# Styled, adapted attention block followed by a gated feed-forward layer

A Trainium2 kernel in raw Bass, and a series of changes to it. Each change is traced through the code, then its result is given.

The kernel runs 32 tiles of 128 tokens through attention, software-pipelined over `for i in range(T)` on five engines, and then 8 groups of 4 tiles through a gated feed-forward layer. fp32 operands are split into a high and a low part, and most products of split operands are formed from three matmuls. Eight PSUM banks (`pair` and B2 to B7) are reused by many steps, and SBUF regions are reused by closing an `ExitStack` and allocating again. The sync engine moves weights, per-head spreads and stores, while the GpSimd engine gathers rows and does elementwise work. Every order between engines comes from counting semaphores such as `A[...]` per tile and `S[...]` per group or chunk.

## The inputs

The reference program's inputs, by name, type and shape:

~~~text
x: float32 [128, 32, 512]
itok_B_0_15: int32 [128]
itok_B_3_7: int32 [128]
L0_cond_weights: float32 [16, 32, 32]
L0_attn_w_qkv: float32 [1536, 512]
L0_attn_q_ln_w: float32 [512]
L0_attn_q_ln_b: float32 [512]
L0_attn_k_ln_w: float32 [512]
L0_attn_k_ln_b: float32 [512]
L0_attn_w_out: float32 [512, 512]
L0_cond2_weight: float32 [8, 512, 512]
L0_ffn_gate_w: float32 [512, 8]
L0_ffn_up_w: float32 [512, 1024]
L0_ffn_down_w: float32 [1024, 512]
L0_ffn_fc1_w: float32 [512, 256]
L0_ffn_fc2_w: float32 [256, 512]
L0_ffn_expert_w: float32 [256, 256]
L0_ffn_ln_gamma: float32 [512]
L0_ffn_ln_beta: float32 [512]
~~~

## The kernel

This version passes the check below. Parts that the changes do not touch are left out, as marked.

~~~python
from contextlib import ExitStack
import numpy as np
import concourse.bass as bass
from concourse import mybir
F32 = mybir.dt.float32
F32R = mybir.dt.float32r
BF16 = mybir.dt.bfloat16
I32 = mybir.dt.int32
ALU = mybir.AluOpType
ACT = mybir.ActivationFunctionType
AX = mybir.AxisListType
P = 128
BATCHES, SEQ, DM = 128, 32, 512
TOKENS = BATCHES * SEQ
BPT = P // SEQ
TILES = TOKENS // P
KC = DM // P
HEADS, HD = 32, 16
HPC = P // HD
HG = HEADS // BPT
ROWS = 2
HPR = HPC // ROWS
RP = P // ROWS
VD = HD + 1
VW = BPT * VD
STYLES = 16
ADAPTERS = 8
SLOTS = (BATCHES + ADAPTERS * (BPT - 1)) // BPT
INNER = 1024
FC = INNER // P
LAT = 256
LC = LAT // P
EXPERTS = 8
GROUP = 4
GROUPS = TILES // GROUP
UP_CHUNKS = KC * INNER // DM
ROUTE_CHUNKS = KC
CHUNKS = UP_CHUNKS + ROUTE_CHUNKS + FC
CLIP = 8.0
SCALE = HD ** -0.5
EPS = 1e-5
MASKED = -1e30
ABSENT = 2.0 ** 17
C_BIAS = 0
C_IDENT = C_BIAS + HEADS * SEQ
C_WMASK = C_IDENT + P
C_ROW = C_WMASK + P
C_SLOT = C_ROW + P
C_VAL = C_SLOT + SLOTS * BPT
C_COL = C_VAL + SEQ
C_PMOD = C_COL + 1
C_POW = C_PMOD + 1
C_SIZE = C_POW + 2
# ... lines 54 to 78 left out
def program(nc, x, style_ids, adapter_ids, style_w, wqkv, wo, qk_ln, w2, w_up, w_down, fc1t, expert,
            fc2, gate, ffn_ln, consts, out):
    x1_rows = nc.dram_tensor("x1_rows", [TOKENS, DM], F32, kind="Internal").ap()
    y_rows = nc.dram_tensor("y_rows", [TOKENS, DM], F32, kind="Internal").ap()
    route_rows = nc.dram_tensor("route_rows", [P, KC, DM], F32, kind="Internal").ap()
    ffn_parts = [nc.dram_tensor(f"ffn_{n}", [CHUNKS, P, DM], F32, kind="Internal").ap() for n in ("high", "low")]
    top = ExitStack()
    def tiles_in(stack):
        def sb(name, shape, dt=F32):
            return stack.enter_context(nc.sbuf_tensor(name, shape, dt))
        return sb
    sb = tiles_in(top)
    def psum(name, shape, dt=F32):
        return top.enter_context(nc.psum_tensor(name, shape, dt))
    def sem(name):
        return top.enter_context(nc.semaphore(name))
# ... lines 95 to 106 left out
    gate_hl = sb("gate_hl", [P, KC, 2, EXPERTS], F32R)
    early = ExitStack()
    esb = tiles_in(early)
    fc1_sb = esb("fc1_sb", [P, LC, DM])
    fc2_sb = esb("fc2_sb", [P, LC, DM])
    latT = esb("latT", [P, LC, DM])
    ex_sb = esb("ex_sb", [P, LC, LAT])
    early.close()
    loaded = ExitStack()
    w2t = tiles_in(loaded)("w2t", [P, KC, DM])
    loaded.close()
    w2_lo = sb("w2_lo", [P, KC, DM], F32R)
    w2_hi = sb("w2_hi", [P, KC, DM], F32R)
    xgT_hi = sb("xgT_hi", [P, DM], F32R)
    xgT_lo = sb("xgT_lo", [P, DM], F32R)
    xg = [sb(f"xg{i}", [P, DM]) for i in range(2)]
    ys = [sb(f"ys{i}", [P, DM]) for i in range(2)]
    XR, VR = 8, 5
    att = ExitStack()
    asb = tiles_in(att)
    wqkv_hi = asb("wqkv_hi", [P, 3, KC, DM], F32R)
    wqkv_lo = asb("wqkv_lo", [P, 3, KC, DM], F32R)
    h_hi = [asb(f"h_hi{i}", [P, KC, P], F32R) for i in range(2)]
# ... lines 130 to 195 left out
    TOK = GROUP * P
# ... lines 197 to 217 left out
    gates = sb("gates", [2 * EXPERTS, TOK])
    gates_t = sb("gates_t", [P, GROUP, 2 * EXPERTS])
    logits = sb("logits", [P, GROUP, EXPERTS])
    best = sb("best", [P, GROUP, 8])
    weight = [sb(f"weight{i}", [P, GROUP]) for i in range(2)]
    fstats = sb("fstats", [P, 6])
    fmv = [sb(f"fmv{i}", [P, 2]) for i in range(2)]
    fve = [sb(f"fve{i}", [P, 1]) for i in range(2)]
    frstd = [sb(f"frstd{i}", [P, 1]) for i in range(2)]
    total = [sb(f"total{i}", [P, DM]) for i in range(2)]
    ot = [sb(f"ot{i}", [P, DM]) for i in range(2)]
    rounding = ExitStack()
    rsb = tiles_in(rounding)
    w_low = rsb("w_low", [P, DM], F32R)
    w_high = rsb("w_high", [P, DM], F32R)
    rounding.close()
    last_k = ExitStack()
    k_last = tiles_in(last_k)("k_last", [P, 2, KC * P], BF16)
    last_k.close()
    x1g = [sb(f"x1g{i}", [P, DM]) for i in range(2)]
    w_raw = x1g[0]
    lnw = cst[:, C_BIAS:C_IDENT].rearrange("p (a n) -> p a n", a=2)
    route_f = [ys[0], ys[1], total[0], total[1]]
    s_cst, s_ids, s_masks, s_qkln = sem("s_cst"), sem("s_ids"), sem("s_masks"), sem("s_qkln")
    s_fc1, s_fc2, s_lat, s_latc = sem("s_fc1"), sem("s_fc2"), sem("s_lat"), sem("s_latc")
    s_route, s_routec, s_kept = sem("s_route"), sem("s_routec"), sem("s_kept")
# ... lines 244 to 248 left out
    STEP_AT_RANK, STEP_FIRST, STEP_ONEHOT = 9, 21, 24
# ... lines 250 to 255 left out
    A = {n: sem(f"a_{n}") for n in names}
    PER = {"bn": 2, "sb": 2, "on": 2, "kx": 16 * HPR, "vx": 16 * BPT}
    T = TILES
    LAG = 6
    LAST = T - LAG - 1
    EARLY = 5
    def slot_up(m):
        return LAST + 1 + 2 * m
    def slot_down(m):
        return LAST + 2 + 2 * m
    def upto(e, name, i):
        if i >= 0:
            e.wait_ge(A[name], PER.get(name, 1) * (i + 1))
    r_raw, r_high, r_bank, r_low, r_kept = (sem(f"r_{n}") for n in ("raw", "high", "bank", "low", "kept"))
    m_gate, m_ghi, m_glo = sem("m_gate"), sem("m_ghi"), sem("m_glo")
    m_up, m_route, m_down = sem("m_up"), sem("m_route"), sem("m_down")
    d_zero, d_w2, d_x = sem("d_zero"), sem("d_w2"), [sem("d_x0"), sem("d_x1")]
    d_y = [sem("d_y0"), sem("d_y1")]
    d_t, d_tc, d_tl, d_m, d_mc = sem("d_t"), sem("d_tc"), sem("d_tl"), sem("d_m"), sem("d_mc")
    d_whi, d_wlo = sem("d_whi"), sem("d_wlo")
    f_ln, f_y = sem("f_ln"), sem("f_y")
    f_x1 = [sem(f"f_res{i}") for i in range(2)]
    f_out = [sem(f"f_out{i}") for i in range(2)]
    fn = ("t", "hi", "lo", "g", "gc", "gt", "gtc", "log", "best", "w", "u", "relu", "act", "uhi", "ulo", "rp", "dr", "route",
          "tot", "bn", "aggr", "eps", "rstd", "gam", "bet", "res")
    S = {n: sem(f"f_{n}_") for n in fn}
    def turned(m, c):
        return ((B4, B5) if m else (B5, B3))[c % 2]
    def first_up(m):
        return 0 if m else EARLY
    def turns(m, f):
        if m:
            return (f - 2,) if 0 <= f - 2 < KC else ()
        return {5: (0,), 6: (1,), 7: (2, 3)}[f]
    def slot_at(m):
        return (1, 3) if m else (5, 6)
    def last_slot(m):
        return min((BPT * GROUP * (m + 1) - 1 + (ADAPTERS - 1) * (BPT - 1)) // BPT, SLOTS - 1)
    with nc.Block() as block:
        @block.sync
        def _(e):
            e.dma_start(cst[:, C_WMASK:C_SIZE], consts[:, C_WMASK:C_SIZE]).then_inc(s_cst, 16)
            for dst, src in ((ids_row[:, :], adapter_ids.broadcast_to([P, BATCHES])),
                             (ids_col[:, :], adapter_ids.rearrange("o b -> b o")),
                             (style_col[:, :], style_ids.rearrange("o b -> b o"))):
                e.dma_start(dst, src).then_inc(s_ids, 16)
            for dst, src in ((ex_sb, expert), (fc1_sb, fc1t)):
                e.dma_start(dst[:, :, :], src).then_inc(s_fc1, 16)
            def load_stage(n):
                e.dma_start(stage[n][:, :, :], wqkv[:, n] if n < 3 else wo).then_inc(s_stage[n], 16)
            load_stage(0)
            e.dma_start(fc2_sb[:, :, :], fc2).then_inc(s_fc2, 16)
            load_stage(1)
            e.wait_ge(a_x[0], 32)
            load_stage(2)
            e.dma_start(qkln[:, :], qk_ln).then_inc(s_qkln, 16)
            e.dma_start(cst[:, 0:C_WMASK], consts[:, 0:C_WMASK]).then_inc(s_masks, 16)
            load_stage(3)
            for c in range(KC):
                e.wait_ge(s_routec, c + 1)
                e.dma_start(route_rows[:, c, :], route_f[c][:, :]).then_inc(s_kept, 16)
            e.dma_start(gate_raw[:, :, :], gate).then_inc(m_gate, 16)
            e.wait_ge(s_tables, 2)
            e.wait_ge(s_route, KC)
            def load_w2(s):
                if s:
                    e.wait_ge(d_m, s)
                adapter = e.value_load(slot_adapter[0:1, s:s + 1], min_val=0, max_val=ADAPTERS - 1)
                e.dma_start(w2t[:, :, :].rearrange("p (o c) n -> p o (c n)", o=1),
                            w2[:, bass.ds(adapter, 1), :]).then_inc(d_w2, 16)
            def load_chunk(n):
                if n:
                    e.wait_ge(r_kept, 32 * n)
                if n < UP_CHUNKS:
                    half = DM * (n % 2)
                    src = w_up[:, n // 2, half:half + DM]
                elif n < UP_CHUNKS + ROUTE_CHUNKS:
                    e.wait_ge(s_kept, 16 * KC)
                    src = route_rows[:, n - UP_CHUNKS, :]
                else:
                    src = w_down[:, n - UP_CHUNKS - ROUTE_CHUNKS, :]
                e.dma_start(w_raw[:, :], src).then_inc(r_raw, 16)
            def keep_chunk(n):
                e.wait_ge(r_high, n + 1)
                e.dma_start(ffn_parts[0][n], w_high[:, :].bitcast(F32)).then_inc(r_kept, 16)
                e.wait_ge(r_low, n + 1)
                e.dma_start(ffn_parts[1][n], w_low[:, :].bitcast(F32)).then_inc(r_kept, 16)
            def load_y(m):
                rows = slice(TOK * m, TOK * m + TOK)
                if m:
                    e.wait_ge(S["t"], KC * m)
                else:
                    upto(e, "pv", T - 1)
                for s in (last_slot(m) - 1, last_slot(m)):
                    e.wait_ge(d_y[s % 2], 16 * (s // 2 + 1))
                e.dma_start(yt[:, :, :], y_rows[rows, :].rearrange("(t p) n -> p t n", p=P)).then_inc(f_y, 16)
            def load_x1(n):
                if n >= 2:
                    e.wait_ge(S["res"], n - 1)
                e.dma_start(x1g[n % 2][:, :], x1_rows[P * n:P * n + P, :]).then_inc(f_x1[n % 2], 16)
            def spread_k(t):
                upto(e, "khi", t)
                upto(e, "klo", t)
                upto(e, "s", t - 1)
                src = k_hl if t < T - 1 else k_last
                for h in range(HPR):
                    e.dma_start(kx[h::HPR, h, :, :], src[h::HPR, :, :]).then_inc(A["kx"], 16)
            def spread_v(t):
                upto(e, "vhi", t)
                upto(e, "vlo", t)
                upto(e, "o", t - 1)
                for b in range(BPT):
                    rows = slice(SEQ * b, SEQ * b + SEQ)
                    e.dma_start(vx[rows, b, :, :, :], v_hl[t % VR][rows, :, :, :]).then_inc(A["vx"], 16)
            def store_x1(t):
                upto(e, "x1", t)
                e.dma_start(x1_rows[P * t:P * t + P, :], x1t[t % 2][:, :]).then_inc(a_store[t % 2], 16)
            for i in range(T):
                if i >= LAG - 1:
                    store_x1(i - 5)
                if i == 2:
                    e.wait_ge(A["ones"], 2 * VR)
                    e.wait_ge(A["zero"], 2)
                if i >= 2:
                    spread_k(i - 2)
                if 0 <= i - 4 < CHUNKS:
                    load_chunk(i - 4)
                if i >= 3:
                    spread_v(i - 3)
                if i == T - 1:
                    load_y(0)
                if i >= LAG - 1:
                    load_w2(i - LAG + 1)
                if 0 <= i - 4 < CHUNKS:
                    keep_chunk(i - 4)
            spread_k(T - 2)
            store_x1(T - 5)
            spread_v(T - 3)
            spread_k(T - 1)
            load_y(1)
            spread_v(T - 2)
            store_x1(T - 4)
            store_x1(T - 3)
            spread_v(T - 1)
            upto(e, "sb", T - 1)
            e.dma_start(cst[:, C_BIAS:C_IDENT], ffn_ln.broadcast_to([P, 2 * DM])).then_inc(f_ln, 16)
            store_x1(T - 2)
            store_x1(T - 1)
            for m in range(GROUPS):
                if m == 0:
                    for n in range(2):
                        e.wait_ge(a_store[n], 16 * (T // 2))
                    e.wait_ge(r_kept, 32 * CHUNKS)
                    upto(e, "kx", T - 1)
                for n in range(GROUP * m, GROUP * m + 2):
                    load_x1(n)
# ... lines 412 to 420 left out
        def _(e):
# ... lines 422 to 431 left out
            def project(t, n, into, name):
                upto(e, "hlo", t)
                e.wait_ge(s_wlo, n + 1)
                hi, lo = h_hi[t % 2], h_lo[t % 2]
                for c in range(KC):
# ... lines 437 to 440 left out
            def values(t, half):
                if half == 0:
                    upto(e, "phi", t)
                    upto(e, "plo", t)
                    upto(e, "vx", t)
                    upto(e, "sb", min(t + 1, T - 1))
                    if t == T - 1:
                        upto(e, "on", t - 1)
                for g in range(HG // 2 * half, HG // 2 * half + HG // 2):
                    dst = pair[:, g // 4, VW * (g % 4):VW * (g % 4) + VW]
                    for k, (a, n) in enumerate(((p_hi, 0), (p_lo, 0), (p_hi, 1))):
                        for j in range(BPT):
                            h = BPT * g + j
                            m = e.matmul(dst[SEQ * j:SEQ * j + SEQ, :], a[:, SEQ * h:SEQ * h + SEQ],
                                         vx[:, :, n, h, :], start=(k == 0), stop=(k == 2),
                                         skip_group_check=True)
                if half:
                    m.then_inc(A["o"], 1)
            def turn_values(t):
                upto(e, "on", t)
                upto(e, "olo", t - 1)
                if t:
                    e.wait_ge(r_low, min(t, CHUNKS))
                for b in range(BPT):
                    m = e.transpose(B4[:, P * b:P * b + P],
                                    on[:, b, :, :].rearrange("p g d -> p (g d)"), ident)
                m.then_inc(A["ot"], 1)
            def out_project(t):
                upto(e, "olo", t)
                e.wait_ge(s_wlo, 4)
                upto(e, "x1", t - 1)
                for j in range(BPT):
                    for k, (a, b) in enumerate(((o_hi, wo_hi), (o_hi, wo_lo), (o_lo, wo_hi))):
                        m = e.matmul(B6, a[:, j, :], b[:, j, :], start=(j == 0 and k == 0),
                                     stop=(j == BPT - 1 and k == 2))
                m.then_inc(A["r"], 1)
            def turn_qk(t, src, done, into, name):
                upto(e, done, t)
                e.wait_ge(s_masks, 16)
                for c in range(KC):
                    m = e.transpose(into[:, P * c:P * c + P], src[:, P * c:P * c + P], ident)
                m.then_inc(A[name], 1)
            def scores(t, half):
                if half == 0:
                    for n in ("qhi", "qlo", "kx"):
                        upto(e, n, t)
                    upto(e, "on", t - 2)
                for c in range(KC // 2 * half, KC // 2 * half + KC // 2):
                    for k, (a, n) in enumerate(((q_hi, 0), (q_lo, 0), (q_hi, 1))):
                        for j in range(BPT):
                            q = slice(SEQ * j, SEQ * j + SEQ)
                            for g in range(ROWS):
                                rows = slice(RP * g, RP * g + RP)
                                m = e.matmul(pair[q, g, P * c:P * c + P], a[rows, c, q],
                                             kx[rows, :, n, P * c + SEQ * j:P * c + SEQ * j + SEQ],
                                             start=(k == 0), stop=(k == 2), skip_group_check=True)
                if half:
                    m.then_inc(A["s"], 1)
# ... lines 499 to 533 left out
                                 start=(k == 0), stop=(k == LC - 1))
                m.then_inc(s_route, 1)
            def turn(m, c):
                n = KC * m + c
                if c == 0:
                    e.wait_ge(f_y, 16 * (m + 1))
                    if m:
                        e.wait_ge(S["gtc"], m)
                        e.wait_ge(S["gc"], m)
                if n >= 2:
                    e.wait_ge(S["lo"], n - 1)
                for t in range(GROUP):
                    k = e.transpose(turned(m, c)[:, P * t:P * t + P], yt[:, t, P * c:P * c + P], ident)
                k.then_inc(S["t"], 1)
            def gate_products(m):
                e.wait_ge(S["lo"], KC * (m + 1))
                e.wait_ge(m_glo, 1)
                for c in range(KC):
                    w = gate_hl[:, c, :, :].rearrange("p a n -> p (a n)")
                    for n, y in enumerate((yT_hi, yT_lo)):
                        k = e.matmul(B4[0:2 * EXPERTS, :], w, y[m % 2][:, c, :],
                                     start=(c == 0 and n == 0), stop=(c == KC - 1 and n == 1))
                k.then_inc(S["g"], 1)
            def turn_gates(m):
                e.wait_ge(S["gc"], m + 1)
                for t in range(GROUP):
                    k = e.transpose(B5[:, 2 * EXPERTS * t:2 * EXPERTS * (t + 1)],
                                    gates[:, P * t:P * t + P], cst[0:2 * EXPERTS, C_IDENT:C_IDENT + 2 * EXPERTS])
                k.then_inc(S["gt"], 1)
            def up(m, f):
                n = FC * m + f
                if f == 0:
                    e.wait_ge(S["lo"], KC * (m + 1))
                if n == 0:
                    e.wait_ge(m_up, 64)
                    upto(e, "khi", T - 1)
                    upto(e, "klo", T - 1)
                if n >= 2:
                    e.wait_ge(S["relu"], n - 1)
                if m and f == 1 and slot_down(m - 1) < SLOTS:
                    e.wait_ge(d_mc, slot_down(m - 1) + 1)
                cols = slice(P * (f % KC), P * (f % KC) + P)
                for c in range(KC):
                    w = UP_CHUNKS // KC * c + f // KC
                    for k, (a, b) in enumerate(((up_hi, yT_hi), (up_hi, yT_lo), (up_lo, yT_hi))):
                        i = e.matmul((B2, B3)[n % 2], a[:, w, cols], b[m % 2][:, c, :],
                                     start=(c == 0 and k == 0), stop=(c == KC - 1 and k == 2))
                i.then_inc(S["u"], 1)
# ... lines 582 to 610 left out
            e.wait_ge(s_t, STEP_FIRST)
            e.matmul(B4[:, 0:1], after[:, :], first[:, :], start=True, stop=True).then_inc(s_tp, 1)
            make_route(0)
            style(0)
# ... lines 615 to 621 left out
            for i in range(T):
# ... lines 623 to 661 left out
                if live(i - 1):
                    upto(e, "cv", i)
                    turn_qk(i - 1, kn[(i - 1) % 2], "kn", B5, "tk")
                if live(i - 2):
                    scores(i - 2, 0)
                if live(i - 4):
                    out_project(i - 4)
                if live(i - 2):
                    scores(i - 2, 1)
            e.wait_ge(d_mc, LAST + 1)
            turn_qk(T - 1, kn[(T - 1) % 2], "kn", B2, "tk")
            turn_qk(T - 1, qn[(T - 1) % 2], "qn", B7, "tq")
            upto(e, "khi", T - 2)
            upto(e, "klo", T - 2)
            turn(0, 0)
            upto(e, "qhi", T - 2)
            upto(e, "qlo", T - 2)
            turn(0, 1)
            values(T - 4, 0)
            values(T - 4, 1)
            turn(0, 2)
            turn(0, 3)
            scores(T - 2, 0)
            scores(T - 2, 1)
            turn_values(T - 4)
            up(0, 0)
            out_project(T - 4)
            values(T - 3, 0)
            values(T - 3, 1)
            up(0, 1)
            turn_values(T - 3)
            scores(T - 1, 0)
            scores(T - 1, 1)
            up(0, 2)
# ... lines 696 to 707 left out
            for m in range(GROUPS):
                ahead = m + 1 < GROUPS
                for f in range(first_up(m), FC):
# ... lines 711 to 713 left out
                    if f == slot_at(m)[0] and slot_up(m) < SLOTS:
                        if m == 0:
                            upto(e, "x1", T - 1)
                        else:
                            e.wait_ge(S["route"], GROUP * m - 1)
                        turn_slot(slot_up(m), B6)
                    if ahead:
                        for c in turns(m, f):
                            turn(m + 1, c)
                    if f == slot_at(m)[1] and slot_up(m) < SLOTS:
                        if m:
                            e.wait_ge(S["route"], GROUP * m)
                        else:
                            upto(e, "qhi", T - 1)
# ... lines 728 to 731 left out
                if slot_down(m) < SLOTS:
                    e.wait_ge(S["relu"], FC * m + FC - 1)
                    turn_slot(slot_down(m), B2)
                for t in range(GROUP):
# ... lines 736 to 738 left out
                    if t == 0 and slot_down(m) < SLOTS:
                        e.wait_ge(S["relu"], FC * m + FC)
                        adapt_slot(slot_down(m), B3)
        @block.scalar
        def _(e):
# ... lines 744 to 748 left out
            def high_w2(s):
                e.wait_ge(d_w2, 16 * (s + 1))
                e.activation(w2_hi[:, :, :], w2t[:, :, :], ACT.Copy).then_inc(d_whi, 1)
            def slot_out(s, bank_):
                e.wait_ge(d_m, s + 1)
                if s == 0:
                    e.wait_ge(s_kept, 16 * KC)
                if s >= 2:
                    e.wait_ge(d_y[s % 2], 16 * (s // 2))
                e.activation(ys[s % 2][:, :], bank_, ACT.Copy).then_inc(d_mc, 1)
            def high_chunk(n):
                e.wait_ge(r_raw, 16 * (n + 1))
                e.activation(w_high[:, :], w_raw[:, :], ACT.Copy).then_inc(r_high, 1)
                upto(e, "olo", n)
                e.activation(B4, w_raw[:, :], ACT.Copy).then_inc(r_bank, 1)
            def fetch(ready, dst, part, first_, count):
                e.dma_start(dst.bitcast(F32), ffn_parts[part][first_:first_ + count].rearrange("c p n -> p c n")) \
                    .then_inc(ready, 16)
            def high_y(m, c):
                e.wait_ge(S["t"], KC * m + c + 1)
                if m >= 2 and c == 0:
                    e.wait_ge(S["dr"], GROUP * (m - 1))
                if m == 1 and c == 0:
                    upto(e, "r", T - 1)
                e.activation(yT_hi[m % 2][:, c, :], turned(m, c), ACT.Copy).then_inc(S["hi"], 1)
            def gates_out(m):
                e.wait_ge(S["g"], m + 1)
                if m:
                    e.wait_ge(S["gt"], m)
                e.activation(gates[:, :], B4[0:2 * EXPERTS, :], ACT.Copy).then_inc(S["gc"], 1)
            def soft_exp(t):
                upto(e, "sub", t)
                e.activation(probs[:, :, :], probs[:, :, :], ACT.Exp).then_inc(A["exp"], 1)
            def high_probs(t):
                upto(e, "pT", t)
                upto(e, "o", t - 1)
                e.activation(p_hi[:, :], probsT[:, :], ACT.Copy).then_inc(A["phi"], 1)
            def high_o(t):
                upto(e, "ot", t)
                upto(e, "r", t - 1)
                e.activation(o_hi[:, :, :].rearrange("p j (b q) -> p j b q", b=BPT),
                             B4.rearrange("p (b j q) -> p j b q", b=BPT, j=BPT), ACT.Copy) \
                    .then_inc(A["ohi"], 1)
# ... lines 792 to 814 left out
            e.wait_ge(s_qkln, 16)
            def scale_q(t, at):
                upto(e, "tq", t)
                for c in range(KC):
                    m = e.activation(at[:, P * c:P * c + P], at[:, P * c:P * c + P], ACT.Identity,
                                     bias=qkln[:, KC + c:KC + c + 1], scale=qkln[:, c:c + 1])
                m.then_inc(A["qT"], 1)
            def scale_k(t, at):
                upto(e, "tk", t)
                for c in range(KC):
                    m = e.activation(at[:, P * c:P * c + P], at[:, P * c:P * c + P], ACT.Identity,
                                     bias=qkln[:, 3 * KC + c:3 * KC + c + 1],
                                     scale=qkln[:, 2 * KC + c:2 * KC + c + 1])
                m.then_inc(A["kT"], 1)
            def high_q(t, at):
                upto(e, "qT", t)
                upto(e, "s", t - 1)
                e.activation(q_hi[:, :, :], at.rearrange("p (c t) -> p c t", c=KC), ACT.Copy) \
                    .then_inc(A["qhi"], 1)
            def high_k(t, at, dst):
                upto(e, "kT", t)
                if t < T - 1:
                    upto(e, "kx", t - 1)
                else:
                    e.wait_ge(r_kept, 32 * CHUNKS)
                e.activation(dst[:, 0, :], at, ACT.Copy).then_inc(A["khi"], 1)
            for i in range(T):
# ... lines 842 to 887 left out
                upto(e, "shift", t)
                for n in ((0, 1) if i < T - 1 else (1, 0)):
                    b = (qn, kn)[n][t % 2]
                    e.activation(b[:, :], b[:, :], ACT.Identity, bias=shift[t % 2][:, n:n + 1],
                                 scale=rstd[t % 2][:, n:n + 1]).then_inc(A[("qn", "kn")[n]], 1)
            def relu(n):
                e.wait_ge(S["u"], n + 1)
                if n >= 2:
                    e.wait_ge(S["ulo"], n - 1)
                e.activation(act[n % 2][:, :], (B2, B3)[n % 2], ACT.Relu).then_inc(S["relu"], 1)
            def high_u(n):
                e.wait_ge(S["act"], n + 1)
                e.activation(u_hi[n % FC][:, :], act[n % 2][:, :], ACT.Copy).then_inc(S["uhi"], 1)
            high_k(T - 2, B5, k_hl)
            high_q(T - 2, B3)
            scale_k(T - 1, B2)
            high_k(T - 1, B2, k_last)
            upto(e, "x1", T - 5)
            high_y(0, 0)
            high_y(0, 1)
            scale_q(T - 1, B7)
            soft_exp(T - 3)
            high_y(0, 2)
            high_y(0, 3)
            high_o(T - 4)
            high_probs(T - 3)
            relu(0)
            high_q(T - 1, B7)
            high_u(0)
            soft_exp(T - 2)
            high_probs(T - 2)
            high_o(T - 3)
            relu(1)
            high_u(1)
            relu(2)
            high_u(2)
            soft_exp(T - 1)
            high_probs(T - 1)
            relu(3)
            high_o(T - 2)
            upto(e, "pT", T - 1)
            upto(e, "x1", T - 3)
            fetch(m_down, down_hi[:, :, :], 0, UP_CHUNKS + ROUTE_CHUNKS, FC)
            high_u(3)
            high_w2(slot_up(0))
            high_o(T - 1)
            upto(e, "plo", T - 1)
            fetch(m_route, route_hi[:, :, :], 0, UP_CHUNKS, ROUTE_CHUNKS)
            fetch(m_route, route_lo[:, :, :], 1, UP_CHUNKS, ROUTE_CHUNKS)
            relu(4)
            upto(e, "vlo", T - 1)
            high_u(4)
            upto(e, "ot", T - 1)
            upto(e, "x1", T - 2)
            fetch(m_down, down_lo[:, :, :], 1, UP_CHUNKS + ROUTE_CHUNKS, FC)
            gates_out(0)
            for m in range(GROUPS):
                ahead = m + 1 < GROUPS
                up_slot, down_slot = slot_up(m) < SLOTS, slot_down(m) < SLOTS
                for f in range(first_up(m), FC):
                    n = FC * m + f
                    if f == slot_at(m)[0] + 1 and up_slot:
                        slot_in(slot_up(m), B6)
                    if f == slot_at(m)[1] + 1 and up_slot:
                        slot_out(slot_up(m), B7)
                    relu(n)
# ... lines 954 to 960 left out
                    if m and f == 0:
                        e.wait_ge(S["dr"], GROUP * m)
                    high_u(n)
                if ahead:
# ... lines 965 to 981 left out
        def _(e):
            def clip(t, src, dst, name):
                e.tensor_scalar(dst, src, CLIP, -CLIP, ALU.min, ALU.max).then_inc(A[name], 1)
            def low_chunk(n):
                e.wait_ge(r_high, n + 1)
                e.wait_ge(r_bank, n + 1)
                e.tensor_tensor(w_low[:, :], B4, w_high[:, :].bitcast(F32), ALU.subtract).then_inc(r_low, 1)
            def low_slot(s, bank_):
                e.wait_ge(d_tc, s + 1)
# ... lines 991 to 993 left out
            def bias_max(t):
                upto(e, "s", t)
                upto(e, "pT", t - 1)
                for n in range(2):
                    h = slice(16 * n, 16 * n + 16)
                    e.scalar_tensor_tensor(probs[:, h, :], pair[:, n, :].rearrange("p (h k) -> p h k", k=SEQ),
                                           SCALE, bias[:, h, :], ALU.mult, ALU.add).then_inc(A["sb"], 1)
                upto(e, "sb", t)
                upto(e, "sub", t - 1)
                e.tensor_reduce(row_max[:, :], probs[:, :, :], AX.X, ALU.max).then_inc(A["max"], 1)
            def low_q(t, at):
                upto(e, "qhi", t)
                upto(e, "s", t - 1)
                e.tensor_tensor(q_lo[:, :, :], at.rearrange("p (c t) -> p c t", c=KC), q_hi[:, :, :],
                                ALU.subtract).then_inc(A["qlo"], 1)
# ... lines 1009 to 1013 left out
            def divide(t):
                upto(e, "o", t)
                o4 = pair[:, :, 0:4 * VW].rearrange("p n (g b v) -> p n g b v", g=4, b=BPT)
                e.reciprocal(recip[:, :, :, :], o4[:, :, :, :, HD]).then_inc(A["rec"], 1)
                upto(e, "rec", t)
                upto(e, "ot", t - 1)
                for n in range(2):
                    e.tensor_tensor(on[:, :, 4 * n:4 * n + 4, :].rearrange("p b g d -> p g b d"),
                                    o4[:, n, :, :, 0:HD],
                                    recip[:, n, :, :].rearrange("p g (b o) -> p g b o", o=1)
                                    .broadcast_to([P, 4, BPT, HD]), ALU.mult).then_inc(A["on"], 1)
            def add_x(t):
                upto(e, "r", t)
                if t >= 2:
                    e.wait_ge(a_store[t % 2], 16 * (t // 2))
                e.tensor_tensor(x1t[t % 2][:, :], B6, xt[t % XR][:, :], ALU.add).then_inc(A["x1"], 1)
            def low_y(m, c):
                e.wait_ge(S["hi"], KC * m + c + 1)
                e.tensor_tensor(yT_lo[m % 2][:, c, :], turned(m, c), yT_hi[m % 2][:, c, :].bitcast(F32),
                                ALU.subtract).then_inc(S["lo"], 1)
            def gate_weights(m):
                e.wait_ge(S["gt"], m + 1)
                e.tensor_copy(gates_t[:, :, :], B5[:, 0:GROUP * 2 * EXPERTS]
                              .rearrange("p (t n) -> p t n", t=GROUP)).then_inc(S["gtc"], 1)
                e.wait_ge(S["gtc"], m + 1)
                e.tensor_tensor(logits[:, :, :], gates_t[:, :, 0:EXPERTS], gates_t[:, :, EXPERTS:2 * EXPERTS],
                                ALU.add).then_inc(S["log"], 1)
                e.wait_ge(S["log"], m + 1)
                for t in range(GROUP):
                    k = e.max(best[:, t, :], logits[:, t, :])
                k.then_inc(S["best"], 1)
                e.wait_ge(S["best"], m + 1)
                e.tensor_tensor(weight[m % 2][:, :], best[:, :, 0], best[:, :, 1], ALU.add).then_inc(S["w"], 1)
            def low_h(t):
                upto(e, "hhi", t)
                upto(e, "pv", t - 2)
                e.tensor_tensor(h_lo[t % 2][:, :, :], B7.rearrange("p (c t) -> p c t", c=KC),
                                h_hi[t % 2][:, :, :].bitcast(F32), ALU.subtract).then_inc(A["hlo"], 1)
            def turn_probs(t):
                upto(e, "exp", t)
                upto(e, "plo", t - 1)
                e.transpose(probsT[:, :], probs[:, :, :].rearrange("p h k -> p (h k)")).then_inc(A["pT"], 1)
            def low_o(t):
                upto(e, "ohi", t)
                upto(e, "r", t - 1)
                e.tensor_tensor(o_lo[:, :, :].rearrange("p j (b q) -> p j b q", b=BPT),
                                B4.rearrange("p (b j q) -> p j b q", b=BPT, j=BPT),
                                o_hi[:, :, :].bitcast(F32).rearrange("p j (b q) -> p j b q", b=BPT),
                                ALU.subtract).then_inc(A["olo"], 1)
            steps = [0]
            def step(i):
                i.then_inc(s_t, 1)
                steps[0] += 1
                e.wait_ge(s_t, steps[0])
# ... lines 1068 to 1096 left out
            assert steps[0] == STEP_FIRST
            def low_weights(n):
                e.wait_ge(s_whi, n + 1)
                hi, dst = (wqkv_hi[:, n], wqkv_lo[:, n]) if n < 3 else (wo_hi[:, :, :], wo_lo[:, :, :])
                e.tensor_tensor(dst, stage[n][:, :, :], hi.bitcast(F32), ALU.subtract).then_inc(s_wlo, 1)
            def finish_start():
                e.wait_ge(s_masks, 16)
                e.wait_ge(s_wlo, 4)
                e.wait_ge(s_tables, 2)
                e.memset(vx[:, :, :, :, :], 0.0).then_inc(A["zero"], 1)
            low_weights(0)
            e.wait_ge(s_tp, 2)
            step(e.scalar_tensor_tensor(slot_no[:, :], B4[:, 0:1], -1.0, first[:, :], ALU.add, ALU.add))
            step(e.scalar_tensor_tensor(column[:, :], slot_no[:, :], float(BPT), place[:, :],
                                        ALU.mult, ALU.add))
            step(e.tensor_scalar(onehot[:, :], cst[:, C_SLOT:C_VAL], column[:, 0:1], None, ALU.is_equal))
            assert steps[0] == STEP_ONEHOT
            low_h(0)
            low_weights(1)
            e.wait_ge(s_tp, 3)
            step(e.tensor_scalar(table_f[2][:, :], B5[:, 0:SLOTS], ABSENT, pmod, ALU.add, ALU.add))
            step(e.tensor_copy(table_f[3][0:1, :], B6[0:1, 0:SLOTS]))
            step(e.tensor_copy(slot_rows[:, :], table_f[2][:, :]))
            e.tensor_copy(slot_adapter[:, :], table_f[3][0:1, :]).then_inc(s_tables, 1)
            low_weights(2)
            e.wait_ge(s_wlo, 3)
            e.memset(kx[:, :, :, :], 0.0).then_inc(A["zero"], 1)
            for i in range(T):
                live = lambda t: 0 <= t < T
                t = i
                if live(i - 3):
                    bias_max(i - 3)
                if live(i - 2):
                    low_q(i - 2, B3)
                    low_k(i - 2, B5, k_hl)
                upto(e, "pq", t)
                upto(e, "tq", t - 2)
# ... lines 1134 to 1167 left out
                if i == 2:
                    e.wait_ge(m_ghi, 1)
                    e.tensor_tensor(gate_hl[:, :, 1, :], gate_raw[:, :, :], gate_hl[:, :, 0, :].bitcast(F32),
                                    ALU.subtract).then_inc(m_glo, 1)
            def square(n):
                e.wait_ge(S["relu"], n + 1)
                e.tensor_tensor(act[n % 2][:, :], act[n % 2][:, :], act[n % 2][:, :], ALU.mult) \
                    .then_inc(S["act"], 1)
            low_k(T - 2, B5, k_hl)
            low_q(T - 2, B3)
            bias_max(T - 3)
            low_k(T - 1, B2, k_last)
            low_y(0, 0)
            divide(T - 4)
            low_y(0, 1)
            low_y(0, 2)
            low_y(0, 3)
            turn_probs(T - 3)
            low_o(T - 4)
            bias_max(T - 2)
            low_q(T - 1, B7)
            square(0)
            add_x(T - 4)
            divide(T - 3)
            turn_probs(T - 2)
            low_o(T - 3)
            square(1)
            bias_max(T - 1)
            square(2)
            add_x(T - 3)
            turn_probs(T - 1)
            divide(T - 2)
            low_o(T - 2)
            square(3)
            divide(T - 1)
            add_x(T - 2)
            low_o(T - 1)
            square(4)
            add_x(T - 1)
            gate_weights(0)
            for m in range(GROUPS):
                for f in range(first_up(m), FC):
                    if f == slot_at(m)[0] + 1 and slot_up(m) < SLOTS:
                        low_slot(slot_up(m), B6)
                    square(FC * m + f)
                    if m + 1 < GROUPS:
                        for c in turns(m, f):
                            low_y(m + 1, c)
                if slot_down(m) < SLOTS:
                    low_slot(slot_down(m), B2)
                for t in range(GROUP):
                    n = GROUP * m + t
                    b = n % 2
# ... lines 1221 to 1245 left out
        def _(e):
            def style(t):
                upto(e, "h", t - 2)
                e.wait_ge(a_x[t % XR], 32 * (t // XR + 1))
                e.tensor_tensor(style_bd[t % 2][:, :, :],
# ... lines 1251 to 1253 left out
                    .then_inc(A["style"], 1)
            def rows(idx, i):
                return bass.IndirectOffsetOnAxis(ap=idx[:, i:i + 1], axis=0)
            def gather_x(t):
                upto(e, "x1", t - XR)
                e.indirect_dma_start(out=xt[t % XR][:, :], out_offset=None, in_=x, in_offset=rows(tile_rows, t)) \
                    .then_inc(a_x[t % XR], 16)
            def gather_style(t):
                e.indirect_dma_start(out=style_rows[t % XR][:, :], out_offset=None, in_=style_w,
                                     in_offset=rows(style_idx, t)).then_inc(a_x[t % XR], 16)
            def gather_slot(s):
                last = min(s, T - 1)
# ... lines 1266 to 1300 left out
            def subtract_max(t):
                upto(e, "max", t)
                e.tensor_tensor(probs[:, :, :], probs[:, :, :],
                                row_max[:, :].rearrange("p (h o) -> p h o", o=1)
                                .broadcast_to([P, HEADS, SEQ]), ALU.subtract).then_inc(A["sub"], 1)
            def low_w2(s):
                e.wait_ge(d_whi, s + 1)
                e.tensor_tensor(w2_lo[:, :, :], w2t[:, :, :], w2_hi[:, :, :].bitcast(F32),
                                ALU.subtract).then_inc(d_wlo, 1)
# ... lines 1310 to 1313 left out
            for i in range(T):
                live = lambda t: 0 <= t < T
                t = i
                if live(i + 2):
                    style(i + 2)
                if i > LAG:
                    scatter_slot(i - LAG - 1)
                if live(i - 3):
                    subtract_max(i - 3)
                if i >= LAG:
                    low_w2(i - LAG)
                if i == 1:
                    e.wait_ge(s_wlo, 3)
                if live(i + 3):
                    gather_x(i + 3)
                    gather_style(i + 3)
                if live(i - 3):
                    low_probs(i - 3)
                if i >= LAG - 1:
                    gather_slot(i - LAG + 1)
                upto(e, "aggr", t)
                e.tensor_scalar(var_eps[t % 2][:, :], mean_var[t % 2][:, :, 1], EPS, None, ALU.add) \
# ... lines 1336 to 1351 left out
                if i == 2:
                    e.wait_ge(s_wlo, 4)
                    e.wait_ge(s_tables, 2)
            def low_u(n):
# ... lines 1356 to 1372 left out
            for m in range(GROUPS):
                up_slot, down_slot = slot_up(m) < SLOTS, slot_down(m) < SLOTS
                for f in range(first_up(m), FC):
                    if m and f == 0:
                        e.wait_ge(S["dr"], GROUP * m)
                    low_u(FC * m + f)
                    if f == slot_at(m)[1] + (1 if m == 0 else 0) and slot_up(m) + 2 < SLOTS:
# ... lines 1380 to 1407 left out
def kernel(x, itok_B_0_15, itok_B_3_7, L0_cond_weights, L0_attn_w_qkv, L0_attn_q_ln_w, L0_attn_q_ln_b,
# ... lines 1409 to 1441 left out
    aps = {n: nc.dram_tensor(f"in_{n}", v.shape, mybir.dt.from_np(v.dtype), kind="ExternalInput").ap()
           for n, v in arrays.items()}
    aps["out"] = nc.dram_tensor("out", (TOKENS, DM), F32, kind="ExternalOutput").ap()
# ... lines 1445 to 1448 left out
~~~

## The check

Each version is built for the chip and then run in the instruction-level simulator with its race detector on. The run must end, and the outputs must be finite and agree with the reference within bounds. A version can fail by a data race (a PSUM bank conflict among them), a semaphore race, a deadlock, NaN or inf, wrong values, a read of memory that it has not written, or a refusal by the build. The simulator fills memory that was never written with NaN and refuses most reads of bytes that still belong to an earlier tile.

## Change 1, to the kernel above

~~~diff
--- before.py
+++ after.py
@@ -224,6 +224,9 @@
     fmv = [sb(f"fmv{i}", [P, 2]) for i in range(2)]
     fve = [sb(f"fve{i}", [P, 1]) for i in range(2)]
     frstd = [sb(f"frstd{i}", [P, 1]) for i in range(2)]
+    first_y = ExitStack()
+    yt_first = tiles_in(first_y)("yt_first", [P, GROUP, DM])
+    first_y.close()
     total = [sb(f"total{i}", [P, DM]) for i in range(2)]
     ot = [sb(f"ot{i}", [P, DM]) for i in range(2)]
     rounding = ExitStack()
@@ -280,7 +283,9 @@
           "tot", "bn", "aggr", "eps", "rstd", "gam", "bet", "res")
     S = {n: sem(f"f_{n}_") for n in fn}
     def turned(m, c):
-        return ((B4, B5) if m else (B5, B3))[c % 2]
+        return (B4, B5)[c % 2] if m else (B4, B6, B5, B3)[c]
+    def rows_of(m):
+        return yt if m else yt_first
     def first_up(m):
         return 0 if m else EARLY
     def turns(m, f):
@@ -342,13 +347,15 @@
                 e.dma_start(ffn_parts[1][n], w_low[:, :].bitcast(F32)).then_inc(r_kept, 16)
             def load_y(m):
                 rows = slice(TOK * m, TOK * m + TOK)
-                if m:
+                if m == 0:
+                    e.wait_ge(s_kept, 16 * KC)
+                elif m == 1:
+                    upto(e, "pv", T - 1)
+                else:
                     e.wait_ge(S["t"], KC * m)
-                else:
-                    upto(e, "pv", T - 1)
                 for s in (last_slot(m) - 1, last_slot(m)):
                     e.wait_ge(d_y[s % 2], 16 * (s // 2 + 1))
-                e.dma_start(yt[:, :, :], y_rows[rows, :].rearrange("(t p) n -> p t n", p=P)).then_inc(f_y, 16)
+                e.dma_start(rows_of(m)[:, :, :], y_rows[rows, :].rearrange("(t p) n -> p t n", p=P)).then_inc(f_y, 16)
             def load_x1(n):
                 if n >= 2:
                     e.wait_ge(S["res"], n - 1)
@@ -382,8 +389,10 @@
                     load_chunk(i - 4)
                 if i >= 3:
                     spread_v(i - 3)
+                if i == T - 4:
+                    load_y(0)
                 if i == T - 1:
-                    load_y(0)
+                    load_y(1)
                 if i >= LAG - 1:
                     load_w2(i - LAG + 1)
                 if 0 <= i - 4 < CHUNKS:
@@ -392,7 +401,6 @@
             store_x1(T - 5)
             spread_v(T - 3)
             spread_k(T - 1)
-            load_y(1)
             spread_v(T - 2)
             store_x1(T - 4)
             store_x1(T - 3)
@@ -540,10 +548,12 @@
                     if m:
                         e.wait_ge(S["gtc"], m)
                         e.wait_ge(S["gc"], m)
-                if n >= 2:
+                if m == 1 and c < 2:
+                    e.wait_ge(S["lo"], KC)
+                elif m:
                     e.wait_ge(S["lo"], n - 1)
                 for t in range(GROUP):
-                    k = e.transpose(turned(m, c)[:, P * t:P * t + P], yt[:, t, P * c:P * c + P], ident)
+                    k = e.transpose(turned(m, c)[:, P * t:P * t + P], rows_of(m)[:, t, P * c:P * c + P], ident)
                 k.then_inc(S["t"], 1)
             def gate_products(m):
                 e.wait_ge(S["lo"], KC * (m + 1))
@@ -670,19 +680,22 @@
                     scores(i - 2, 1)
             e.wait_ge(d_mc, LAST + 1)
             turn_qk(T - 1, kn[(T - 1) % 2], "kn", B2, "tk")
+            upto(e, "olo", T - 5)
+            turn(0, 0)
             turn_qk(T - 1, qn[(T - 1) % 2], "qn", B7, "tq")
+            upto(e, "x1", T - 5)
+            turn(0, 1)
             upto(e, "khi", T - 2)
             upto(e, "klo", T - 2)
-            turn(0, 0)
+            turn(0, 2)
             upto(e, "qhi", T - 2)
             upto(e, "qlo", T - 2)
-            turn(0, 1)
+            turn(0, 3)
             values(T - 4, 0)
             values(T - 4, 1)
-            turn(0, 2)
-            turn(0, 3)
             scores(T - 2, 0)
             scores(T - 2, 1)
+            e.wait_ge(S["lo"], 1)
             turn_values(T - 4)
             up(0, 0)
             out_project(T - 4)
@@ -898,6 +911,9 @@
             def high_u(n):
                 e.wait_ge(S["act"], n + 1)
                 e.activation(u_hi[n % FC][:, :], act[n % 2][:, :], ACT.Copy).then_inc(S["uhi"], 1)
+            def square(n):
+                e.wait_ge(S["relu"], n + 1)
+                e.activation(act[n % 2][:, :], act[n % 2][:, :], ACT.Square).then_inc(S["act"], 1)
             high_k(T - 2, B5, k_hl)
             high_q(T - 2, B3)
             scale_k(T - 1, B2)
@@ -905,36 +921,41 @@
             upto(e, "x1", T - 5)
             high_y(0, 0)
             high_y(0, 1)
-            scale_q(T - 1, B7)
-            soft_exp(T - 3)
             high_y(0, 2)
             high_y(0, 3)
+            soft_exp(T - 3)
+            scale_q(T - 1, B7)
             high_o(T - 4)
             high_probs(T - 3)
             relu(0)
+            square(0)
+            high_u(0)
             high_q(T - 1, B7)
-            high_u(0)
             soft_exp(T - 2)
             high_probs(T - 2)
             high_o(T - 3)
             relu(1)
+            square(1)
             high_u(1)
             relu(2)
+            square(2)
             high_u(2)
             soft_exp(T - 1)
             high_probs(T - 1)
+            high_o(T - 2)
             relu(3)
-            high_o(T - 2)
+            square(3)
+            high_u(3)
             upto(e, "pT", T - 1)
             upto(e, "x1", T - 3)
             fetch(m_down, down_hi[:, :, :], 0, UP_CHUNKS + ROUTE_CHUNKS, FC)
-            high_u(3)
             high_w2(slot_up(0))
             high_o(T - 1)
             upto(e, "plo", T - 1)
             fetch(m_route, route_hi[:, :, :], 0, UP_CHUNKS, ROUTE_CHUNKS)
             fetch(m_route, route_lo[:, :, :], 1, UP_CHUNKS, ROUTE_CHUNKS)
             relu(4)
+            square(4)
             upto(e, "vlo", T - 1)
             high_u(4)
             upto(e, "ot", T - 1)
@@ -1180,29 +1201,24 @@
             low_y(0, 0)
             divide(T - 4)
             low_y(0, 1)
+            turn_probs(T - 3)
             low_y(0, 2)
             low_y(0, 3)
-            turn_probs(T - 3)
             low_o(T - 4)
             bias_max(T - 2)
             low_q(T - 1, B7)
-            square(0)
             add_x(T - 4)
             divide(T - 3)
             turn_probs(T - 2)
             low_o(T - 3)
-            square(1)
             bias_max(T - 1)
-            square(2)
             add_x(T - 3)
             turn_probs(T - 1)
             divide(T - 2)
             low_o(T - 2)
-            square(3)
             divide(T - 1)
             add_x(T - 2)
             low_o(T - 1)
-            square(4)
             add_x(T - 1)
             gate_weights(0)
             for m in range(GROUPS):
~~~

The change moves group 0's rows into yt_first, loads them earlier, gives turn(0, c) the banks B4, B6, B5, B3, and moves the early squares to the scalar engine. Two things are to be checked: whether yt_first's span from load_y(0) to turn(0, 3) avoids every other use of total and ot, and whether each turn(0, c) writes its bank only after that bank's earlier readers finish.

`yt_first` is [128, 4, 512] fp32, 8 KiB per partition, released just before `total` and `ot`, four tensors of 2 KiB, so it lies over them. Earlier, `total` serves as `route_f[2]` and `route_f[3]`; the stores that read `route_f` raise `s_kept` to 64, and `load_y(0)` waits for `16 * KC` = 64. Later, the group loops of the vector and scalar engines stand behind `low_y(0, 3)` and `high_y(0, 3)`, which need `S["t"]` >= 4 from `turn(0, 3)`. The span is clear.

`turn(0, 0)` writes B4 after `upto(e, "olo", T - 5)`, so `low_o(27)` has read it. `turn(0, 1)` writes B6 after `upto(e, "x1", T - 5)`, so `add_x(27)` has. B5 follows `khi` and `klo` of tile 30, and B3 follows `qhi` and `qlo` of tile 30. Next writers are held too: `turn_values(T - 4)` by `S["lo"]` >= 1, and `out_project(T - 4)` and `up(0, 1)` by the `S["lo"]` >= 4 of `up(0, 0)`.

Scalar squares 0 to 4 raise `S["act"]` to 5, and the vector engine resumes at `first_up(0)` = 5, so each chunk is squared once.

Verdict: it passes the check.

Result: the version passed the check.

## Change 2, to the kernel above

~~~diff
--- before.py
+++ after.py
@@ -1103,7 +1103,7 @@
                 e.wait_ge(s_masks, 16)
                 e.wait_ge(s_wlo, 4)
                 e.wait_ge(s_tables, 2)
-                e.memset(vx[:, :, :, :, :], 0.0).then_inc(A["zero"], 1)
+                e.memset(kx[:, :, :, :], 0.0).then_inc(A["zero"], 1)
             low_weights(0)
             e.wait_ge(s_tp, 2)
             step(e.scalar_tensor_tensor(slot_no[:, :], B4[:, 0:1], -1.0, first[:, :], ALU.add, ALU.add))
~~~

The change makes the memset in finish_start clear kx where it cleared vx, leaving the later memset of kx before the loop as it is. Two things are to be checked: whether every element of vx that values reads has been written before the read, and whether both memsets of kx finish before spread_k(0) writes into it.

`values` multiplies by `vx[:, :, n, h, :]`, which takes all 128 partitions and all four blocks of dim 1. `spread_v` writes `vx[rows, b, :, :, :]`, 32 partitions of one block per copy, so its four copies fill 4 of the 16 partition-by-block squares. The other 12 were covered by the memset that now names `kx`. That memset stood behind `e.wait_ge(s_wlo, 4)`, and `s_wlo` counts the reads of `stage`, so the bytes held loaded weights before. The first `values(0, 0)` therefore contracts over squares that `vx` never wrote.

The memset before the loop waits for `s_wlo` >= 3. The one in `finish_start` waits for 4, and the vector code up to the loop calls `low_weights` for 0, 1 and 2 only, so the fourth increment comes after the first memset. Each adds one to `A["zero"]`, and the sync engine waits for 2 before `spread_k(0)`. `kx` is in order.

The count of 2 says nothing about `vx`, however, so the pipeline proceeds and `values` reads memory that still belongs to an earlier tensor; a chip would multiply stale bytes.

Verdict: it reads memory that it has not written, or goes out of bounds.

Result: the version read memory that it had not written, or went out of bounds.

~~~text
RuntimeError: Attempt to read data for sbuf tensor vx (id: 102) accessed memory that's potentially conflicting with
  - stage2 (line 88, 
~~~

## Change 3, to the kernel above

~~~diff
--- before.py
+++ after.py
@@ -224,6 +224,9 @@
     fmv = [sb(f"fmv{i}", [P, 2]) for i in range(2)]
     fve = [sb(f"fve{i}", [P, 1]) for i in range(2)]
     frstd = [sb(f"frstd{i}", [P, 1]) for i in range(2)]
+    first_y = ExitStack()
+    yt_first = tiles_in(first_y)("yt_first", [P, GROUP, DM])
+    first_y.close()
     total = [sb(f"total{i}", [P, DM]) for i in range(2)]
     ot = [sb(f"ot{i}", [P, DM]) for i in range(2)]
     rounding = ExitStack()
@@ -280,7 +283,9 @@
           "tot", "bn", "aggr", "eps", "rstd", "gam", "bet", "res")
     S = {n: sem(f"f_{n}_") for n in fn}
     def turned(m, c):
-        return ((B4, B5) if m else (B5, B3))[c % 2]
+        return (B4, B5)[c % 2] if m else (B4, B6, B5, B3)[c]
+    def rows_of(m):
+        return yt if m else yt_first
     def first_up(m):
         return 0 if m else EARLY
     def turns(m, f):
~~~

The change reserves and releases yt_first, adds rows_of without calling it, and gives turn(0, c) the banks B4, B6, B5, B3, leaving all waits alone. Two things are to be checked: whether turn(0, 1) writes B6 only after add_x(T - 5) has read it, and whether B4 is free of low_o(T - 5) before turn(0, 0) and read by low_y(0, 0) before turn_values(T - 4).

`out_project(27)`, at i == 31, writes B6, and `add_x(27)` reads it. `store_x1(T - 1)` needs 32 increments of `A["x1"]`; the vector tail calls `add_x` for tiles 28 to 31, so the 28 through `add_x(27)` precede `low_q(T - 2, B3)` in that queue. The tensor engine waits for `qlo` of tile 30 before `turn(0, 1)`. The Trainium skill's PSUM page states that the VectorE queue is strict FIFO, so `add_x(27)` is through with B6. The next writer, `out_project(T - 4)`, follows `up(0, 0)`, whose `S["lo"]` >= 4 includes `low_y(0, 1)`.

`out_project(27)` itself waited for `A["olo"]` >= 28, so `high_o(27)` and `low_o(27)` had left B4, and `turn_values(27)` had waited for `r_low` >= 20, all chunks. `turn(0, 2)` waits for `S["lo"]` >= 1, which is `low_y(0, 0)`, and stands ahead of `turn_values(T - 4)`.

B5 and B3 are released by the waits on tile 30's `khi`, `klo`, `qhi` and `qlo`. `high_y` and `low_y` also call `turned`, so readers follow. The 8 KiB of `yt_first` are retaken by `total` and `ot`, so the peak does not rise.

Verdict: it passes the check.

Result: the version passed the check.

## Change 4, on top of change 1

~~~diff
--- before.py
+++ after.py
@@ -949,13 +949,13 @@
             upto(e, "pT", T - 1)
             upto(e, "x1", T - 3)
             fetch(m_down, down_hi[:, :, :], 0, UP_CHUNKS + ROUTE_CHUNKS, FC)
+            high_u(3)
             high_w2(slot_up(0))
             high_o(T - 1)
             upto(e, "plo", T - 1)
             fetch(m_route, route_hi[:, :, :], 0, UP_CHUNKS, ROUTE_CHUNKS)
             fetch(m_route, route_lo[:, :, :], 1, UP_CHUNKS, ROUTE_CHUNKS)
             relu(4)
-            square(4)
             upto(e, "vlo", T - 1)
             high_u(4)
             upto(e, "ot", T - 1)
~~~

The change adds a call of high_u(3) before high_w2(slot_up(0)) and removes the call of square(4) on the scalar engine. Two things are to be checked: whether S["act"] can reach the 5 that high_u(4) waits for, and whether S["uhi"] still rises once per chunk, so that each wait on it stands for the chunk it names.

After `square(3)` the scalar engine has raised `S["act"]` to 4, and `high_u(4)` waits for 5. With the call of `square(4)` gone, the next increment is the vector engine's `square(FC * m + f)` at f = `first_up(0)` = 5, which waits for `S["relu"]` >= 6. Only `relu(0)` to `relu(4)` come earlier, and `relu(5)` stands behind `high_u(4)` in the scalar queue. So `high_u(4)` waits for `square(5)`, that for `relu(5)`, and that for `high_u(4)`: a closed circle.

`high_u(3)` is now called twice, and each call writes `u_hi[3]` and raises `S["uhi"]`. Five increments then stand for chunks 0 to 3. The second call waits for `S["act"]` >= 4, which comes from `square(3)`, ahead of the first call. Between the calls lie waits on `pT` and `x1` and one `fetch`; none waits on `S["uhi"]`.

The second write of `u_hi[3]` is therefore unordered against the first, a data race, and it is met before the circle because it precedes `high_u(4)`. Both copy the same `act[1]`, so that overlap alone would not alter a chip's values.

Verdict: it fails with a data race.

Result: the version failed with a data race.

~~~text
RaceCondition: Single-core race (core 0)
WRITE(u_hi3) without proper synchronization with prior op WRITE(u_hi3) which is Activation instruction #692, but this WRITE is only synchronized with Activation instructions through #691.
Prior Instruction I-15500 : ACT Activation wait:S[f_act_]>=4 out=[dt.float32r@u_hi3_set:[[512, 128], [1, 512]]] in=[dt.float32@act1_set:[[512, 128], [1, 512]], 0, 1, 0] func=ActivationFunctionType.Copy  update:S[f_uhi_]++1
Current Instruction I-15505 : ACT Activation wait:S[f_act_]>=4 out=[dt.float32r@u_hi3_set:[[512, 128], [1, 512]]] in=[dt.float32@act1_set:[[512, 128], [1, 512]], 0, 1, 0] func=ActivationFunctionType.Copy  update:S[f_uhi_]++1
~~~

## Change 5, to the kernel above

~~~diff
--- before.py
+++ after.py
@@ -898,6 +898,9 @@
             def high_u(n):
                 e.wait_ge(S["act"], n + 1)
                 e.activation(u_hi[n % FC][:, :], act[n % 2][:, :], ACT.Copy).then_inc(S["uhi"], 1)
+            def square(n):
+                e.wait_ge(S["relu"], n + 1)
+                e.activation(act[n % 2][:, :], act[n % 2][:, :], ACT.Square).then_inc(S["act"], 1)
             high_k(T - 2, B5, k_hl)
             high_q(T - 2, B3)
             scale_k(T - 1, B2)
@@ -905,10 +908,10 @@
             upto(e, "x1", T - 5)
             high_y(0, 0)
             high_y(0, 1)
-            scale_q(T - 1, B7)
-            soft_exp(T - 3)
             high_y(0, 2)
             high_y(0, 3)
+            soft_exp(T - 3)
+            scale_q(T - 1, B7)
             high_o(T - 4)
             high_probs(T - 3)
             relu(0)
~~~

The change defines an uncalled square on the scalar engine and moves high_y(0, 2) and high_y(0, 3) ahead of soft_exp(T - 3) and scale_q(T - 1), which trade places. Two things are to be checked: whether turn(0, 2) and turn(0, 3) can finish without soft_exp(T - 3) or scale_q(T - 1), and whether B7 keeps tile T - 1's q until high_q(T - 1) and low_q(T - 1) read it.

On the tensor engine `turn(0, 2)` and `turn(0, 3)` follow `values(T - 4, 1)`. `values(T - 4, 0)` waits for `phi`, `plo` and `vx` of tile 28 and `sb` of tile 29; `bias_max(T - 3)` gives the last, ahead of `low_y(0, 0)` in the vector queue. The two turns then need `S["lo"]` >= 1 and >= 2, from `low_y(0, 0)` and `low_y(0, 1)`. Between those stands `divide(T - 4)`, which waits for `o` of tile 28 and `ot` of tile 27. `turn_probs(T - 3)`, which needs `soft_exp(T - 3)`, stands behind `low_y(0, 3)`. `scale_q(T - 1)` raises `qT` for `high_q(T - 1, B7)`, still later in the scalar queue. So `S["t"]` reaches 3 and 4 without either moved call.

After `turn_qk(T - 1, ...)` fills B7, the tensor engine's calls up to `scores(T - 1, 0)` write B5 and B3, `pair`, B4, B2 and B6. `scores(T - 1, 0)` waits for `qhi` and `qlo` to reach 32, which follows both reads of B7. `scale_q(T - 1, B7)` still precedes `high_q(T - 1, B7)`, whose wait for `qT` covers it, and `low_q` waits for `qhi`. B7 keeps its contents until both have read it.

Verdict: it passes the check.

Result: the version passed the check.
